# A change to a kernel

A Trainium2 kernel in raw Bass. Each change is traced through the code before it is run; then its result is given, and at the end why.

## The inputs

The reference program's inputs, by name, type and shape:

~~~text
x: float32 [12500, 32]
src: int32 [400000]
dst: int32 [400000]
edge_attr_10: float32 [400000, 10]
edge_attr_3: float32 [400000, 3]
edge_attr_32: float32 [400000, 32]
edge_weight: float32 [400000]
L1_gnn_u: float32 [1, 4]
L1_gnn_m1_g1: float32 [64]
L1_gnn_m1_b1: float32 [64]
L1_gnn_m1_w1: float32 [64, 64]
L1_gnn_m1_c1: float32 [64]
L1_gnn_m1_g2: float32 [64]
L1_gnn_m1_b2: float32 [64]
L1_gnn_m1_w2: float32 [64, 64]
L1_gnn_m1_c2: float32 [64]
L1_gnn_m1_g3: float32 [64]
L1_gnn_m1_b3: float32 [64]
L1_gnn_m1_w3: float32 [64, 64]
L1_gnn_m1_c3: float32 [64]
L1_gnn_m2_g1: float32 [96]
L1_gnn_m2_b1: float32 [96]
L1_gnn_m2_w1: float32 [96, 96]
L1_gnn_m2_c1: float32 [96]
L1_gnn_m2_g2: float32 [96]
L1_gnn_m2_b2: float32 [96]
L1_gnn_m2_w2: float32 [96, 96]
L1_gnn_m2_c2: float32 [96]
L1_gnn_m2_g3: float32 [96]
L1_gnn_m2_b3: float32 [96]
L1_gnn_m2_w3: float32 [96, 32]
L1_gnn_m2_c3: float32 [32]
L2_gnn_w: float32 [4, 32, 32]
L2_gnn_fc_w: float32 [1, 64]
L2_gnn_fc_b: float32 [1]
L2_gnn_bias: float32 [32]
L3_gnn_fc1_w1: float32 [10, 16]
L3_gnn_fc1_w2: float32 [16, 512]
L3_gnn_fc2_w1: float32 [10, 16]
L3_gnn_fc2_w2: float32 [16, 384]
~~~

## The kernel

This version passes the check below. Parts that the changes do not touch are left out, as marked.

~~~python
from contextlib import ExitStack
import numpy as np
import concourse.bass as bass
from concourse import mybir
P = 128
T = 5
SLOTS = 5
N, E, F = 12500, 400000, 32
NB = -(-N // P)
NP = NB * P
GROUPS = E // (P * T)
ITERS = GROUPS // SLOTS
# ... lines 13 to 30 left out
ONE, FULL = 1, 16
# ... lines 32 to 41 left out
def rep(ap, axis, n):
    a = ap.unsqueeze(axis)
    shape = list(a.shape)
    shape[axis] = n
    return a.broadcast_to(shape)
# ... lines 47 to 66 left out
HALF_WINDOWS = 2 * NB
HALF_P = P // 2
WIDE = F + 1
SPLIT = 100
# ... lines 71 to 86 left out
    _, n, further = half_window_of(nc, dve, m, s, GROUPS - 1)
    before = further + GROUPS - 1
# ... lines 89 to 91 left out
    before = further + g
# ... lines 93 to 105 left out
    _, n, further = half_window_of(nc, pe, m, s, g)
    before = further + g
# ... lines 108 to 110 left out
            mm = nc.tensor.matmul(m["ps"][7][:, 0:width], hot[:, t * P:(t + 1) * P], rows[:, t, :],
                                  start=t == 0, stop=t == T - 1)
# ... lines 113 to 154 left out
def key_row_of(m, g, rows="key_rows"):
# ... lines 156 to 186 left out
                link(nc.vector.tensor_copy(before, m["ps"][5][0:GC, c:c + 1]))
# ... lines 188 to 209 left out
                nc.tensor.transpose(m["ps"][c][0:GC, 0:P], m["least"][:, cols], m["ident"][:, :])
                mm = nc.tensor.transpose(m["ps"][c][0:GC, P:2 * P], m["most"][:, cols], m["ident"][:, :])
            mm.then_inc(s["turned"], 1)
            pe.wait_ge(s["counted"], ONE + 1)
            nc.tensor.matmul(m["ps"][5][0:GC, 0:SLOTS], m["before"][0:GC, 0:GC], m["wide"][0:GC, :], start=True, stop=True)
            nc.tensor.matmul(m["ps"][6][0:GC, 0:SLOTS], m["ones"][0:GC, 0:GC], m["wide"][0:GC, :],
                             start=True, stop=True).then_inc(s["prefixed"], 1)
# ... lines 217 to 232 left out
                mm = nc.tensor.transpose(m["ps"][k][0:width, (i % 4) * P:(i % 4 + 1) * P], m["keys"][:, i * P:i * P + width],
                                         m["ident"][:, :])
# ... lines 235 to 287 left out
def stage_setup(nc, m, s):
    with nc.Block() as block:
# ... lines 290 to 300 left out
        def _(act):
            with act.Fori(0, ITERS) as i:
                for j in range(SLOTS):
                    act.wait_ge(s["attr_in"][j], 16 * (i + 1))
                    act.wait_ge(s["attr_used"][j], ONE + i)
                    nc.scalar.square(m["attr_square"][j][:, :], m["attr"][j][:, :]).then_inc(s["squared"], 1)
# ... lines 307 to 315 left out
        def _(dve):
# ... lines 317 to 321 left out
            nc.vector.tensor_scalar(m["ident"][:, :], m["ramp"][:, :], m["part"][:, :], None, ALU.is_equal)
            nc.vector.tensor_scalar(m["before"][:, :], m["ramp"][:, :], m["part"][:, :], None, ALU.is_gt)
# ... lines 324 to 330 left out
            with dve.Fori(0, ITERS) as i:
                for j in range(SLOTS):
# ... lines 333 to 336 left out
                    nc.vector.tensor_tensor(cut(m["hot_high"][j][:, :], t=T), rep(m["high"][:, cols], 2, NB),
                                            rep(m["ramp"][:, 0:NB], 1, T), ALU.is_equal).then_inc(s["hot"], 1)
# ... lines 339 to 345 left out
        def _(pe):
            pe.wait_ge(s["zero"], ONE + 1)
            for k in (1, 2):
                nc.tensor.matmul(m["ps"][k][:, 0:T * F], m["zeros"][:, :], m["zero_row"][:, 0:T * F], start=True, stop=False,
                                 skip_group_check=True)
            nc.tensor.matmul(m["ps"][3][:, 0:T * NB], m["zeros"][:, :], m["zero_row"][:, 0:T * NB], start=True, stop=False,
                             skip_group_check=True)
            with pe.Fori(0, ITERS) as i:
                for j in range(SLOTS):
# ... lines 355 to 357 left out
                        mm = nc.tensor.matmul(m["ps"][3][:, t * NB:(t + 1) * NB], m["hot_low"][j][:, t * P:(t + 1) * P],
                                              m["hot_high"][j][:, t * NB:(t + 1) * NB],
                                              start=False, stop=False, skip_group_check=True)
                    mm.then_inc(s["counted"][j], 1)
                    pe.wait_ge(s["squared"], ONE + SLOTS * i + j + 1)
                    nc.tensor.matmul(m["ps"][1][:, 0:T * F], m["ones"][:, :], m["attr"][j][:, :],
                                     start=False, stop=False, skip_group_check=True)
                    nc.tensor.matmul(m["ps"][2][:, 0:T * F], m["ones"][:, :], m["attr_square"][j][:, :],
                                     start=False, stop=False, skip_group_check=True).then_inc(s["attr_used"][j], 1)
            nc.tensor.matmul(m["ps"][3][:, 0:T * NB], m["zeros"][:, :], m["zero_row"][:, 0:T * NB], start=False, stop=True,
                             skip_group_check=True).then_inc(s["histogram"], 1)
# ... lines 369 to 376 left out
    def at(self, i, n):
        return self.per * i + n
# ... lines 379 to 406 left out
            mm = nc.tensor.matmul(m["ps"][2 + t // 4][:, t % 4 * P:(t % 4 + 1) * P], m["hot_low"][n][:, t * P:(t + 1) * P],
                                  m["ident_half"][:, :], start=True, stop=True)
# ... lines 409 to 430 left out
            mm = nc.tensor.matmul(m["ps"][COUNT_BANK][:, wide], m["hot_low"][n][:, tile], m["hot_high"][n][:, wide],
                                  start=False, stop=False, skip_group_check=True)
# ... lines 433 to 445 left out
def stage_convolve(nc, m, s):
    W = F + 1
# ... lines 448 to 455 left out
            mm = nc.tensor.matmul(m["ps"][0][32 * q:32 * q + 2 * K16, 0:QE], m["w_hidden"][rows, :], m["emb"][j][rows, :], start=True, stop=True)
# ... lines 457 to 464 left out
    with nc.Block() as block:
        @block.vector
        def _(dve):
# ... lines 468 to 475 left out
            left = m["tmp"][:, :].rearrange("p (b f) -> p b f", f=F)
            split = m["x_split"][:, :].rearrange("p (b w) -> p b w", w=SPLIT)
# ... lines 478 to 480 left out
            for k in range(PIECES):
                piece = split[:, :, WIDE * k:WIDE * k + F]
# ... lines 483 to 485 left out
            nc.vector.nop().then_inc(s["scaled"], 1)
            link(nc.vector.memset(m["acc"][:, 0:HALF_WINDOWS * W], 0.0))
            link(nc.vector.tensor_copy(m["ps"][RAMP_BANK][:, 0:P], m["ramp"][:, :]))
# ... lines 489 to 495 left out
            def sums(i, j):
# ... lines 497 to 499 left out
                nc.vector.nop().then_inc(s["used"][j], 1)
# ... lines 501 to 517 left out
        def _(act):
# ... lines 519 to 524 left out
            for turn in (2, 3):
                act.wait_ge(s["to_root"], ONE + turn)
                nc.scalar.activation(m["root"][:, :], m["root"][:, :], ACT.Sqrt).then_inc(s["rooted"], 1)
# ... lines 528 to 530 left out
        def _(pe):
            pe.wait_ge(s["scaled_hidden"], ONE + 2)
            nc.tensor.matmul(m["ps"][COUNT_BANK][:, 0:T * NB], m["ident"][:, :], m["base"][:, :], start=True, stop=False,
                             skip_group_check=True)
# ... lines 535 to 545 left out
        def _(sp):
# ... lines 547 to 549 left out
            sp.wait_ge(s["scaled"], ONE + 1)
            sp.dma_start(m["split_table"].rearrange("(b p) w -> p b w", p=P),
                         m["x_split"][:, :].rearrange("p (b w) -> p b w", w=SPLIT)).then_inc(s["stored"], 16)
            def load(i, j):
                g = SLOTS * i + j
                sp.wait_ge(s["used"][j], ONE + i)
# ... lines 556 to 587 left out
        def _(pool):
            pool.wait_ge(s["stored"], 16)
            with pool.Fori(0, ITERS) as i:
                for j in range(SLOTS):
                    pool.wait_ge(s["indexed"][j], 16 * (i + 1))
                    pool.wait_ge(s["used"][j], ONE + i)
# ... lines 594 to 599 left out
H = 64
# ... lines 601 to 616 left out
def stage_bases(nc, m, s):
# ... lines 618 to 620 left out
    with nc.Block() as block:
        @block.vector
        def _(dve):
# ... lines 624 to 631 left out
            nc.vector.nop().then_inc(s["spanned"], 1)
            dve.wait_ge(s["prefixed"], ONE + 1)
            link(nc.vector.tensor_copy(total, m["ps"][1][:, 0:NB]))
# ... lines 635 to 643 left out
            link(nc.vector.tensor_tensor(at, at, m["ps"][0][:, 0:NB], ALU.add))
# ... lines 645 to 651 left out
            nc.tensor.matmul(m["ps"][0][:, 0:NB], m["before"][:, :], m["spans"][:, :], start=True, stop=True)
            nc.tensor.matmul(m["ps"][1][:, 0:NB], m["ones"][:, :], m["spans"][:, :], start=True, stop=True).then_inc(s["prefixed"], 1)
def stage_edges_first(nc, m, s):
# ... lines 655 to 658 left out
    with nc.Block() as block:
        @block.sync
        def _(sp):
            sp.dma_start(m["x_table"].rearrange("(b p) f -> p b f", p=P), x).then_inc(s["stored"], 16)
            for k, name in enumerate(("m1_w1", "m1_c1", "m1_g1", "m1_b1")):
                sp.dma_start(m["sb_" + name][:, :], m[name]).then_inc(s["weights"], 16)
# ... lines 665 to 694 left out
        def _(dve):
# ... lines 696 to 704 left out
                nc.vector.tensor_copy(row[:, 0:F], m["ps"][0][0:1, k * F:(k + 1) * F])
# ... lines 706 to 709 left out
            dve.wait_ge(s["weights"], 64)
            norm_columns(nc, dve, link, s, 1, m["bn"], E, m["sb_m1_g1"][:, :], m["sb_m1_b1"][:, :], C2)
            nc.vector.tensor_scalar(m["w"][0:C2, 0:H], m["sb_m1_w1"][:, :], m["bn"][0:C2, 2:3], None, ALU.mult).then_inc(s["folded"], 1)
            dve.wait_ge(s["shifted"], ONE + 1)
            link(nc.vector.tensor_tensor(m["bias"][0:H, 0:1], m["sb_m1_c1"][:, :], m["ps"][0][0:H, 0:1], ALU.add))
            nc.vector.tensor_scalar(m["bias"][0:H, 1:2], m["bias"][0:H, 0:1], SLOPE, None, ALU.mult).then_inc(s["biased"], 1)
# ... lines 716 to 721 left out
            def bend(i, j):
# ... lines 723 to 725 left out
                dve.wait_ge(s["lifted"], ONE + g + 1)
                dve.wait_ge(s["a1_out"][j], FULL + 16 * i)
                a1 = m["a1"][j]
# ... lines 729 to 734 left out
                nc.vector.bn_stats(m["stats"][:, bass.ds(g * 12 + 6, 6)], a1[:, 512:]).then_inc(s["counted"], 1)
# ... lines 736 to 741 left out
        def _(act):
            roots_act(nc, act, s, 1, m["bn"][0:C2, 1:2])
            act.wait_ge(s["biased"], ONE + 1)
            with act.Fori(0, ITERS) as i:
                for j in range(SLOTS):
                    g = SLOTS * i + j
                    act.wait_ge(s["multiplied"], ONE + g + 1)
                    nc.scalar.activation(m["lift"][j % 2][:, :], product(), ACT.Identity, bias=m["bias"][0:H, 1:2],
                                         scale=SLOPE).then_inc(s["lifted"], 1)
                    act.wait_ge(s["a1_made"], ONE + g + 1)
                    act.dma_start(m["a1_dram"][bass.ds(g, 1)].rearrange("g h e -> (g h) e"), m["a1"][j][:, :]).then_inc(s["a1_out"][j], 16)
# ... lines 753 to 757 left out
        def _(pe):
            pe.wait_ge(s["node_sums"], ONE + 1)
            nc.tensor.matmul(m["ps"][0][:, 0:C2], m["ones"][:, :], m["sums"][:, :], start=True, stop=True).then_inc(s["totals"], 1)
            pe.wait_ge(s["rowed"], ONE + 1)
            for k in range(2):
                mm = nc.tensor.matmul(m["ps"][0][0:C2, k:k + 1], m["total_row"][0:1, k * C2:(k + 1) * C2], m["ones"][0:1, 0:1],
                                      start=True, stop=True)
            mm.then_inc(s["columns"], 1)
            pe.wait_ge(s["folded"], ONE + 1)
            nc.tensor.matmul(m["ps"][0][0:H, 0:1], m["sb_m1_w1"][:, :], m["bn"][0:C2, 3:4], start=True, stop=True).then_inc(s["shifted"], 1)
            pe.wait_ge(s["biased"], ONE + 1)
# ... lines 769 to 775 left out
                    mm = nc.tensor.transpose(to, m["rows"][j][:, t * C2:(t + 1) * C2], m["ident"][:, :])
# ... lines 777 to 783 left out
                nc.tensor.matmul(m["ps"][4][0:H, :], m["w"][0:C2, 0:H], flipped[:, 0:512], start=True, stop=True)
                nc.tensor.matmul(m["ps"][5][0:H, 0:P], m["w"][0:C2, 0:H], flipped[:, 512:],
                                 start=True, stop=True).then_inc(s["multiplied"], 1)
# ... lines 787 to 791 left out
HEADS = 4
XA = F + HEADS
# ... lines 794 to 813 left out
PRODUCT_BANKS = (0, 1, 2, 3, 6)
SECOND_AHEAD = 3
def stage_edges_second(nc, m, s):
    W = H + 1
    bank = lambda j: m["ps"][PRODUCT_BANKS[j]][:, 0:T * H]
    pieces = lambda j: m["pieces"][j][:, :].rearrange("p (t k w) -> p t k w", t=T, k=PIECES)
    piece = lambda j, k: pieces(j)[:, :, k, 0:H]
    there = lambda i, j, ahead: not isinstance(i, int) or 0 <= SLOTS * i + j + ahead < GROUPS
    at = lambda i, j, ahead: (i + (j + ahead) // SLOTS, (j + ahead) % SLOTS)
    early = lambda i, g: isinstance(i, int) and g < SLOTS
    def in_steps(eng, step):
        for j in range(SLOTS - SECOND_AHEAD, SLOTS):
            step(-1, j)
        for j in range(SLOTS):
            step(0, j)
        with eng.Fori(1, ITERS - 1) as i:
            for j in range(SLOTS):
# ... lines 831 to 845 stand in the diff
        pe.wait_ge(s["hot_in"][j], 16 * (i + 1))
        visits_pe(nc, pe, m, s, g, j, m["pieces"][j][:, :].rearrange("p (t w) -> p t w", t=T), PIECES * W)
    def lift_act(act, i, j):
        g = SLOTS * i + j
        act.wait_ge(s["products"][j], ONE + i + 1)
        if not (isinstance(i, int) and g == 0):
            act.wait_ge(s["a2_made"], ONE + g)
        nc.scalar.activation(m["lift2"][:, :], bank(j), ACT.Copy, scale=SLOPE).then_inc(s["lifted"], 1)
    def first_piece_act(act, i, j):
        g = SLOTS * i + j
        act.wait_ge(s["a2_made"], ONE + g + 1)
        if not early(i, g):
            act.wait_ge(s["used"], ONE + g - SLOTS + 1)
        nc.scalar.copy(piece(j, 0), cut(m["rows"][j][:, :], t=T)).then_inc(s["piece"], 1)
    def square_act(act, i, j):
        g = SLOTS * i + j
        act.wait_ge(s["squares_used"], ONE + g)
        nc.scalar.square(m["ps"][5][:, 0:T * H], m["rows"][j][:, :]).then_inc(s["squared"], 1)
    def second_piece_act(act, i, j):
        act.wait_ge(s["rest"], ONE + SLOTS * i + j + 1)
        nc.scalar.copy(piece(j, 1), cut(m["rest"][:, :], t=T)).then_inc(s["second_piece"], 1)
# ... lines 867 to 875 left out
    def rest_pool(pool, i, j):
        g = SLOTS * i + j
        pool.wait_ge(s["piece"], ONE + g + 1)
        if not (isinstance(i, int) and g == 0):
            pool.wait_ge(s["split"], ONE + g)
        nc.gpsimd.tensor_tensor(cut(m["rest"][:, :], t=T), cut(m["rows"][j][:, :], t=T), piece(j, 0), ALU.subtract).then_inc(s["rest"], 1)
    def last_piece_pool(pool, i, j):
        g = SLOTS * i + j
        pool.wait_ge(s["second_piece"], ONE + g + 1)
        nc.gpsimd.tensor_tensor(piece(j, 2), cut(m["rest"][:, :], t=T), piece(j, 1), ALU.subtract).then_inc(s["split"], 1)
# ... lines 886 to 889 left out
    def bend_dve(dve, i, j):
        g = SLOTS * i + j
        dve.wait_ge(s["lifted"], ONE + g + 1)
        if not early(i, g):
            dve.wait_ge(s["split"], ONE + g - SLOTS + 1)
        nc.vector.tensor_tensor(m["rows"][j][:, :], bank(j), m["lift2"][:, :], ALU.max).then_inc(s["a2_made"], 1)
    def squares_dve(dve, i, j):
        g = SLOTS * i + j
        dve.wait_ge(s["squared"], ONE + g + 1)
        dve.wait_ge(s["squares_used"], ONE + g)
        nc.vector.tensor_tensor(m["square_acc"][:, :], m["square_acc"][:, :], m["ps"][5][:, 0:T * H], ALU.add).then_inc(s["squares_used"], 1)
    def step_dve(dve, i, j):
        if there(i, j, 2):
            bend_dve(dve, *at(i, j, 2))
        if there(i, j, 1):
            squares_dve(dve, *at(i, j, 1))
        if there(i, j, 0):
# ... lines 907 to 913 stand in the diff
    with nc.Block() as block:
        @block.sync
        def _(sp):
            for name in ("m1_w2", "m1_g2", "m1_b2"):
                sp.dma_start(m["sb_" + name][:, :], m[name]).then_inc(s["weights"], 16)
            sp.dma_start(m["sb_m1_c2"][:, :], m["m1_c2"].broadcast_to([P, H])).then_inc(s["weights"], 16)
            sp.dma_start(m["keys"][:, :], m["keys_dram"]).then_inc(s["weights"], 16)
            def load(i, j):
# ... lines 922 to 932 stand in the diff
            with sp.Fori(1, SCAN + 1) as i:
                for j in range(SLOTS):
                    load(i, j)
                blank_sp(sp, m, s, i - 1)
            with sp.Fori(SCAN + 1, ITERS) as i:
                for j in range(SLOTS):
                    load(i, j)
            sp.wait_ge(s["blank_out"], 16 * SCAN)
            halves_sp(sp, m, s, W)
        @block.scalar
        def _(act):
            roots_act(nc, act, s, 1, m["a1_stats"][0:H, 1:2])
            in_steps(act, lambda i, j: step_act(act, i, j))
# ... lines 946 to 954 stand in the diff
            link(nc.vector.memset(m["acc"][:, :], 0.0))
            link(nc.vector.tensor_copy(m["ps"][RAMP_BANK][:, 0:P], m["ramp"][:, :]))
            link(nc.vector.memset(m["square_acc"][:, :], 0.0))
            for j in range(SLOTS):
                link(nc.vector.memset(m["pieces"][j][:, :], 0.0))
                link(nc.vector.memset(pieces(j)[:, :, 0, H], 1.0))
# ... lines 961 to 969 stand in the diff
            halves_dve(nc, dve, link, m, s, W)
            dve.wait_ge(s["square_totals"], ONE + 1)
            nc.vector.tensor_copy(m["square_sum"][0:H, :], m["ps"][2][0:H, 0:1])
        @block.tensor
        def _(pe):
# ... lines 975 to 980 stand in the diff
                mm = nc.tensor.matmul(m["ps"][2][0:H, 0:1], m["square_acc"][:, t * H:(t + 1) * H], m["ones"][:, 0:1],
                                      start=t == 0, stop=t == T - 1)
            mm.then_inc(s["square_totals"], 1)
        @block.gpsimd
        def _(pool):
            in_steps(pool, lambda i, j: step_pool(pool, i, j))
SLAB = 7
SLABS = NB // SLAB
assert SLABS * SLAB == NB and NCHUNKS * CHUNK == N
def stage_nodes(nc, m, s):
    W = H + 1
    SW = SLAB * P
    with nc.Block() as block:
        @block.sync
        def _(sp):
            for name in m["node_weights"]:
                sp.dma_start(m["sb_" + name][:, :], m[name]).then_inc(s["weights"], 16)
            sp.wait_ge(s["cleared"], ONE + 1)
            sp.dma_start(m["c3_row"][H:H + 1, :], m["m1_c3"]).then_inc(s["weights"], 16)
# ... lines 1000 to 1004 left out
        def _(act):
# ... lines 1006 to 1011 left out
            for layer in range(3):
                for turn in ((2, 3), (4,), (5,))[layer]:
                    act.wait_ge(s["to_root"], ONE + turn)
                    nc.scalar.activation(roots[turn - 2], roots[turn - 2], ACT.Sqrt).then_inc(s["rooted"], 1)
                act.wait_ge(s["biased"], ONE + layer + 1)
                with act.Fori(0, NCHUNKS) as c:
                    act.wait_ge(s["product"], ONE + layer * NCHUNKS + c + 1)
                    if layer < 2:
                        act.wait_ge(s["bent"], ONE + layer * NCHUNKS + c)
                        nc.scalar.activation(m["node_lift"][:, :], m["ps"][0][0:W96, 0:CHUNK], ACT.Identity,
                                             bias=m["bias96"][0:W96, :]).then_inc(s["lifted"], 1)
                    else:
                        nc.scalar.activation(m["x_turned"][:, bass.ds(c * CHUNK, CHUNK)], m["ps"][0][0:F, 0:CHUNK],
                                             ACT.Identity, bias=m["bias96"][0:F, :]).then_inc(s["lifted"], 1)
            act.wait_ge(s["lifted"], ONE + 3 * NCHUNKS)
# ... lines 1027 to 1029 left out
            act.wait_ge(s["to_root"], ONE + 6)
            nc.scalar.activation(m["root"][:, :], m["root"][:, :], ACT.Sqrt).then_inc(s["rooted"], 1)
        @block.vector
        def _(dve):
# ... lines 1034 to 1041 left out
            dve.wait_ge(s["weights"], 16 * (len(m["node_weights"]) + 1))
# ... lines 1043 to 1045 left out
            nc.vector.nop().then_inc(s["folded"], 1)
# ... lines 1047 to 1072 left out
            nc.vector.nop().then_inc(s["folded"], 1)
            for layer in range(3):
                wide = W96 if layer < 2 else F
                dve.wait_ge(s["shifted"], ONE + layer + 1)
                c_in = (m["sb_m2_c1"], m["sb_m2_c2"], m["sb_m2_c3"])[layer]
                nc.vector.tensor_tensor(m["bias96"][0:wide, :], m["ps"][6][0:wide, 0:1], c_in[:, :], ALU.add).then_inc(s["biased"], 1)
                if layer == 2:
                    break
                with dve.Fori(0, NCHUNKS) as c:
                    n = layer * NCHUNKS + c
                    dve.wait_ge(s["lifted"], ONE + n + 1)
# ... lines 1084 to 1093 left out
                nc.vector.nop().then_inc(s["folded"], 1)
# ... lines 1095 to 1097 left out
                nc.vector.tensor_tensor(here, here, m["ps"][1][:, 0:SLAB * F], ALU.add).then_inc(s["added"], 1)
# ... lines 1099 to 1102 left out
        def _(pe):
            pe.wait_ge(s["summed"], ONE + 1)
            nc.tensor.matmul(m["ps"][0][0:H, 0:1], m["sums"][:, 0:H], m["ones"][:, 0:1], start=True, stop=True).then_inc(s["totals"], 1)
            pe.wait_ge(s["folded"], ONE + 1)
            nc.tensor.matmul(m["ps"][0][0:W, 0:H], m["fold3"][:, :], m["sb_m1_w3"][:, :], start=True, stop=True).then_inc(s["w3_made"], 1)
# ... lines 1108 to 1114 left out
                    nc.tensor.transpose(m["ps"][b // 4][0:W, cols], m["acc_slab"][:, b * W:(b + 1) * W], m["ident"][:, :])
                    mm = nc.tensor.transpose(m["ps"][2 + b // 4][0:F, cols], m["x_slab"][:, b * F:(b + 1) * F], m["ident"][:, :])
# ... lines 1117 to 1120 left out
                nc.tensor.matmul(m["ps"][4][0:H, :], m["w3"][0:W, :], m["acc_turned"][0:W, 0:512], start=True, stop=True)
                nc.tensor.matmul(m["ps"][5][0:H, 0:SW - 512], m["w3"][0:W, :], m["acc_turned"][0:W, 512:],
                                 start=True, stop=True).then_inc(s["agged"], 1)
            for layer in range(3):
                wide = W96 if layer < 2 else F
                pe.wait_ge(s["folded"], ONE + layer + 2)
                if layer == 0:
                    nc.tensor.matmul(m["ps"][6][0:wide, 0:1], m["sb_m2_w1a"][:, :], m["bn_agg"][0:H, 3:4], start=True, stop=False)
                    mm = nc.tensor.matmul(m["ps"][6][0:wide, 0:1], m["sb_m2_w1x"][:, :], m["bn_x"][0:F, 3:4], start=False, stop=True)
                else:
                    w = (m["sb_m2_w2"], m["sb_m2_w3"])[layer - 1]
                    mm = nc.tensor.matmul(m["ps"][6][0:wide, 0:1], w[:, :], m["bn_h"][0:W96, 3:4], start=True, stop=True)
                mm.then_inc(s["shifted"], 1)
                with pe.Fori(0, NCHUNKS) as c:
                    cols = bass.ds(c * CHUNK, CHUNK)
                    pe.wait_ge(s["lifted"], ONE + layer * NCHUNKS + c)
# ... lines 1137 to 1151 left out
PIECES = 3
def stage_attention_tables(nc, m, s):
    with nc.Block() as block:
        @block.sync
        def _(sp):
            sp.dma_start(m["sb_w_out"][:, :], m["att_w_out"]).then_inc(s["weights"], 16)
            sp.dma_start(m["sb_fc"][:, :], m["att_fc"]).then_inc(s["weights"], 16)
            sp.dma_start(m["sb_fc_b"][:, :], m["att_fc_b"].broadcast_to([P, 1])).then_inc(s["weights"], 16)
# ... lines 1160 to 1163 left out
            left = m["left"]
            sp.dma_start(left[0:HALF_P, NB * XA:HALF_WINDOWS * XA], left[HALF_P:P, 0:NB * XA]).then_inc(s["halves_in"], 16)
            sp.dma_start(left[HALF_P:P, NB * XA:(HALF_WINDOWS - 1) * XA], left[0:HALF_P, XA:NB * XA]).then_inc(s["halves_in"], 16)
# ... lines 1167 to 1174 left out
        def _(pe):
            pe.wait_ge(s["weights"], 48)
# ... lines 1177 to 1216 left out
        def _(dve):
            link = Chain(dve, s["step"])
            left = m["left"][:, :].rearrange("p (b c) -> p b c", c=XA)
# ... lines 1220 to 1223 left out
            dve.wait_ge(s["weights"], 48)
# ... lines 1225 to 1232 left out
            nc.vector.nop().then_inc(s["own_done"], 1)
# ... lines 1234 to 1241 left out
            nc.vector.nop().then_inc(s["last_made"], 1)
# ... lines 1243 to 1251 left out
            nc.vector.nop().then_inc(s["carried"], 1)
# ... lines 1253 to 1258 left out
            nc.vector.nop().then_inc(s["keyed"], 1)
# ... lines 1260 to 1268 left out
            rest = m["left"][:, :].rearrange("p (b c) -> p b c", c=XA)
            pieces = m["row_pieces"][:, :].rearrange("p (b k c) -> p b k c", k=PIECES, c=XA)
# ... lines 1271 to 1274 left out
def stage_attention_scatter(nc, m, s):
# ... lines 1276 to 1297 left out
    def own_pe(pe, i, j):
# ... lines 1299 to 1304 left out
        for t in range(T):
            mm = nc.tensor.matmul(owned(j, t), m["hot_turned"][j][:, t * P:(t + 1) * P], of_window(first), start=t % 3 == 0, stop=True,
                                  skip_group_check=True)
        mm.then_inc(s["owned"], 1)
        with pe.If(n > 1), pe.Fori(1, n) as k:
            w = nc.s_assert_within(first + k, 0, HALF_WINDOWS - 1, skip_runtime_bounds_check_because="visits end in the last window")
            turn_spare_pe(nc, pe, m, s, further, k, spare_bank)
            for t in range(T):
                mm = nc.tensor.matmul(owned(j, t), m["turned_more"][:, t * P:(t + 1) * P], of_window(w), start=False, stop=True,
                                      skip_group_check=True)
            mm.then_inc(s["more_owned"], 1)
    with nc.Block() as block:
# ... lines 1317 to 1344 left out
        def _(dve):
            nc.vector.tensor_copy(m["ident_half"][:, :], m["ident"][:, :]).then_inc(s["halved"], 1)
# ... lines 1347 to 1371 left out
def stage_attention_weigh(nc, m, s):
# ... lines 1373 to 1383 left out
    def tops_dve(dve, i, j):
# ... lines 1385 to 1403 left out
        ins.then_inc(s["shifted"], 1)
# ... lines 1405 to 1414 left out
    with nc.Block() as block:
# ... lines 1416 to 1448 left out
        def _(act):
# ... lines 1450 to 1452 left out
            def turn(i, j):
                n = VSLOTS * i + j
                act.wait_ge(s["shifted"], ONE + n + 1)
# ... lines 1456 to 1477 left out
        def _(dve):
            def sums(i, j):
                sums_dve(dve, i, j)
                nc.vector.nop().then_inc(s["rows_free"][j], 1)
# ... lines 1482 to 1566 left out
def stage_attention_unite(nc, m, s):
    W = HF + HEADS
# ... lines 1569 to 1709 left out
def stage_directions(nc, m, s):
    with nc.Block() as block:
# ... lines 1712 to 1743 left out
        def _(dve):
# ... lines 1745 to 1756 left out
            left = m["squared"][:, 0:HALF_WINDOWS * F].rearrange("p (b e w) -> p b e w", e=4, w=U8)
            link(nc.vector.tensor_copy(m["squared"][:, 0:NB * F], m["tmp"][:, :]))
            dve.wait_ge(s["halves_in"], 32)
            for k in range(PIECES):
                piece = m["x_pieces"][:, :].rearrange("p (b e k w) -> p b e k w", e=4, k=PIECES, w=U8)[:, :, :, k, :]
                piece, rest = (v.rearrange("p b e w -> p (b e) w") for v in (piece, left))
# ... lines 1763 to 1793 left out
def stage_tensor_product(nc, m, s):
    W = F
# ... lines 1796 to 1806 left out
    pieces = lambda j: m["pieces"][j][:, :].rearrange("p (t e) -> p t e", t=T)
    piece = lambda j, k: pieces(j)[:, :, k * W:(k + 1) * W]
# ... lines 1809 to 1812 left out
    def at(i, j, off):
        return i + (j + off) // SLOTS, (j + off) % SLOTS
    def tile_of(j, k, off):
        return (k + (j + off) // SLOTS) % ROUNDS
    def there(i, j, off):
        return not isinstance(i, int) or 0 <= SLOTS * i + j + off < GROUPS
# ... lines 1819 to 1872 left out
    def pool_pieces(pool, i, j):
        g = SLOTS * i + j
        pool.wait_ge(s["piece"], ONE + g + 1)
        rest = cut(m["rest"][:, :], t=T)
# ... lines 1877 to 1879 left out
    def pool_prepare(pool, i, j, k, turn):
# ... lines 1881 to 1887 left out
        nc.gpsimd.tensor_tensor(part, u[:, :, 0:3, K16:2 * K16], rep(r, 3, K16), ALU.mult).then_inc(s["multiplied"], 1)
        nc.gpsimd.tensor_tensor(u[:, :, 0:3, 0:K16], rep(u[:, :, 3, K16:2 * K16], 2, 3), rep(r, 3, K16), ALU.mult).then_inc(s["multiplied"], 1)
# ... lines 1890 to 1901 left out
    def act_first_piece(act, i, j):
        act.wait_ge(s["edge_rows"], ONE + SLOTS * i + j + 1)
        nc.scalar.copy(piece(j, 0), cut(m["rows"][j][:, :], t=T)[:, :, U8:ST]).then_inc(s["piece"], 1)
    def act_second_piece(act, i, j):
        act.wait_ge(s["rest"], ONE + SLOTS * i + j + 1)
        nc.scalar.copy(piece(j, 1), cut(m["rest"][:, :], t=T)).then_inc(s["second_piece"], 1)
# ... lines 1908 to 1940 left out
    def dve_join(dve, i, j):
# ... lines 1942 to 1944 left out
        nc.vector.tensor_reduce(m["u"][:, :].rearrange("p (b w) -> p b w", w=F)[:, :, K16 + U8:F],
                                m["ps"][0][:, 0:T * OWN].rearrange("p (b k w) -> p b w k", k=PIECES, w=U8), AX.X, ALU.add).then_inc(s["joined"], 1)
# ... lines 1947 to 1950 left out
    def dve_first(dve, i, j, half):
# ... lines 1952 to 1954 left out
        for pair in range(2):
            dve.wait_ge(s["brackets"], ONE + CHUNKS * (SLOTS * i + j) + 2 * half + pair + 1)
            nc.vector.tensor_tensor(m["first"][2 * half + pair][:, :].rearrange("p (k e) -> p k e", k=2), bank_pair(4 + 2 * pair, width),
                                    rep(m["h1"][j][:, columns(half)], 1, 2), ALU.mult).then_inc(s["weighted"], 1)
# ... lines 1959 to 1965 left out
    def dve_totals(dve, i, j, k):
# ... lines 1967 to 1973 left out
        nc.vector.tensor_tensor(along, out[:, :, 1:4, 0:K16], rep(r, 3, K16), ALU.mult).then_inc(s["along"], 1)
        nc.vector.tensor_tensor(vectors, rep(out[:, :, 0, K16:K16 + U8], 2, 3), rep(r, 3, U8), ALU.mult).then_inc(s["vector_parts"], 1)
# ... lines 1976 to 1987 left out
    def dve_rows(dve, i, j):
# ... lines 1989 to 1992 left out
        nc.vector.tensor_tensor(rows[:, :, K16:ST].rearrange("p t (w c) -> p t c w", c=3),
                                m["vectors"][:, :].rearrange("p (t c w) -> p t c w", t=T, c=3),
                                rep(rows[:, :, 0:U8], 2, 3), ALU.mult).then_inc(s["edge_rows"], 1)
# ... lines 1996 to 2130 left out
    def pe_first_visit(pe, i, j):
        g = SLOTS * i + j
        pe.wait_ge(s["split"], ONE + g + 1)
# ... lines 2134 to 2136 left out
        pe_product(sums_at(0), pieces(j), m["hot_half"][j]).then_inc(s["first_summed"], 1)
    def pe_further_visits(pe, i, j, n):
        with pe.If(n > 1):
# ... lines 2140 to 2144 left out
            with pe.Fori(1, visits) as k:
                pe.wait_ge(s["more_hot"], ONE + further + k)
                pe_product(sums_at(1), pieces(j), m["onehot_more"]).then_inc(s["summed"], 1)
                pe.wait_ge(s["added"], ONE + further + k)
    def pe_own(pe, i, j, k, first):
# ... lines 2150 to 2155 left out
        for t in range(T):
            mm = nc.tensor.matmul(owned(t), turned_tile(j, k)[:, t * P:(t + 1) * P], of_block(first), start=t == 0, stop=True,
                                  skip_group_check=True)
        mm.then_inc(s["owned"], 1)
    def pe_own_further(pe, i, j, n):
        g = SLOTS * i + j
        of_block = lambda b: m["x_pieces"][:, bass.ds(b * OWN, OWN)]
        with pe.If(n > 1):
            begin, visits, further = half_window_of(nc, pe, m, s, g)
            with pe.Fori(1, visits) as k:
                b = nc.s_assert_within(begin + k, 0, HALF_WINDOWS - 1, skip_runtime_bounds_check_because="visits end in the last window")
                turn_spare_pe(nc, pe, m, s, further, k, spare_bank)
                for t in range(T):
                    mm = nc.tensor.matmul(owned(t), m["turned_more"][:, t * P:(t + 1) * P], of_block(b), start=False, stop=True,
                                          skip_group_check=True)
# ... lines 2171 to 2202 left out
    with nc.Block() as block:
# ... lines 2204 to 2251 left out
        def _(dve):
# ... lines 2253 to 2278 left out
            nc.vector.nop().then_inc(s["finished"], 1)
# ... lines 2280 to 2295 left out
def build(nc, d):
    with ExitStack() as ctx:
# ... lines 2298 to 2311 left out
        def sb(name, cols, dt=F32, parts=P, into=None):
            t = (into or ctx).enter_context(nc.sbuf_tensor(f"{name}_{nc.next_id()}", [parts, cols], dt))
            m[name] = t
            return t
# ... lines 2316 to 2354 left out
        with ExitStack() as scope:
# ... lines 2356 to 2362 left out
            with ExitStack() as inner:
# ... lines 2364 to 2368 left out
                m["attr_square"] = [inner.enter_context(nc.sbuf_tensor(f"attr_square{j}", [P, T * F], F32)) for j in range(SLOTS)]
                stage_setup(nc, m, sems("setup", "going squared step zero loaded x_loaded iota hot histogram", "counted attr_in attr_used"))
            with ExitStack() as inner:
                sb("spans", NB, into=inner); sb("span_quotient", NB, I32, into=inner); sb("span_total", NB, into=inner)
                m["base_sum"] = [inner.enter_context(nc.sbuf_tensor(f"base_sum{k}", [P, NB], F32)) for k in range(2)]
                stage_bases(nc, m, sems("bases", "step spanned prefixed"))
            def rank_tiles(into, n):
                for name, cols, dt in (("hot_low", T * P, BF16), ("hot_high", T * NB, BF16), ("equal", T * P, BF16), ("src_row", T * P, I32)):
                    m[name] = [into.enter_context(nc.sbuf_tensor(f"{name}_{nc.next_id()}", [P, cols], dt)) for k in range(n)]
            with ExitStack() as turns:
                hot_tiles(turns, BF16)
                with ExitStack() as inner:
# ... lines 2381 to 2383 left out
                    stage_windows(nc, m, sems("window", "loaded step extremes turned counted prefixed tabled stored"))
                with ExitStack() as inner:
                    sb("firsts_int", GROUPS, I32, into=inner); sb("firsts", GROUPS, into=inner); sb("odd", GROUPS, into=inner)
                    sb("turn_words", GROUPS, I32, parts=1, into=inner); sb("row_first", GROUPS, I32, parts=1, into=inner); sb("row_visits", GROUPS, I32, parts=1, into=inner)
                    sb("rows_turned", full_rows(COLS)[1] * 4 * P, into=inner)
                    stage_keys(nc, m, sems("keys", "loaded step keyed worded stored turned copied key_out"))
                with ExitStack() as inner:
                    m["rows"] = [inner.enter_context(nc.sbuf_tensor(f"rows{j}", [P, T * SPLIT], BF16)) for j in range(SLOTS)]
                    m["index"] = [inner.enter_context(nc.sbuf_tensor(f"index{j}", [P, T], I32)) for j in range(SLOTS)]
                    m["emb"] = [inner.enter_context(nc.sbuf_tensor(f"emb{j}", [P, QE], F32)) for j in range(SLOTS)]
                    m["layer"] = [inner.enter_context(nc.sbuf_tensor(f"layer{j}", [P, QE], F32)) for j in range(SLOTS)]
                    sb("acc_moved", NB * (F + 1), into=inner)
                    m["key_row"] = [m["acc_moved"][:, j * T * P:(j + 1) * T * P] for j in range(SLOTS)]
                    m["hot_turned"] = [inner.enter_context(nc.sbuf_tensor(f"hot_turned{j}", [P, T * P], BF16)) for j in range(SLOTS)]
                    sb("w_hidden", 2 * K16, into=inner); sb("x_split", NB * SPLIT, BF16, into=inner); sb("joined", WIDE, into=inner)
                    rank_tiles(inner, RANKED[0])
                    stage_convolve(nc, m, sems("conv", RANK_SEMS + " to_root rooted going going_sp step cleared scaled gained stored windows first_hot more_hot summed added all_added halves_in "
                                               "weights_in scaled_hidden bent", "gathered indexed used emb_in hidden hidden_out key_in hot_turned hot_out turned_out src_row_in"))
            with ExitStack() as inner:
                def slots(name, cols, dt=F32, parts=P):
                    m[name] = [inner.enter_context(nc.sbuf_tensor(f"{name}_{nc.next_id()}", [parts, cols], dt))
                               for _ in range(SLOTS)]
                slots("rows", T * C2); slots("index", T, I32); slots("a1", T * P, parts=H)
                m["lift"] = [inner.enter_context(nc.sbuf_tensor(f"lift{j}", [H, T * P], F32)) for j in range(2)]
                m["flipped"] = [inner.enter_context(nc.sbuf_tensor(f"flipped{k}", [C2, T * P], F32)) for k in range(2)]
                rank_tiles(inner, RANKED[1])
                sb("stats", GROUPS * 12, parts=H, into=inner)
                sb("bn", 8, into=inner); sb("bias", 2, into=inner); sb("sums", C2, into=inner); sb("total_row", 2 * C2, into=inner)
# ... lines 2412 to 2423 stand in the diff
                          m2_g1x=[F, 1], m2_b1x=[F, 1], m2_w1x=[F, W96], m2_c1=[W96, 1], m2_g2=[W96, 1], m2_b2=[W96, 1],
                          m2_w2=[W96, W96], m2_c2=[W96, 1], m2_g3=[W96, 1], m2_b3=[W96, 1], m2_w3=[W96, F], m2_c3=[F, 1])
            m["node_weights"] = tuple(shapes)
            for name, (parts, cols) in shapes.items():
                sb("sb_" + name, cols, parts=parts, into=inner)
            sb("h", NP, parts=W96, into=inner); sb("x_turned", NP, parts=F, into=inner)
            m["acc_slab"] = m["tmp"][:, 0:SLAB * (H + 1)]; m["x_slab"] = m["tmp"][:, 512:512 + SLAB * F]
            sb("acc_turned", SLAB * P, into=inner); m["out_slab"] = m["acc_turned"][0:F, :]; m["node_lift"] = m["acc_turned"][0:W96, 0:CHUNK]
            sb("stats", NCHUNKS * 6, into=inner); sb("stats_x", NCHUNKS * 6, into=inner)
            for name in ("bn3", "bn_agg", "bn_x", "bn_h"):
                sb(name, 8, into=inner)
            sb("fold3", H + 1, parts=H, into=inner); sb("w3", H, into=inner); sb("c3_row", H, into=inner)
            sb("wa", W96, parts=H, into=inner); sb("wx", W96, parts=F, into=inner); sb("wh", W96, parts=W96, into=inner)
            sb("bias96", 1, into=inner); sb("sums", H, into=inner); sb("no_marks", 2 * LONG, into=inner); sb("marks", 2 * NB, into=inner)
            stage_nodes(nc, m, sems("nodes", "step to_root rooted going weights cleared turned slab product bent lifted biased turned_back summed totals folded w3_made w3_out flipped agged agg_out measured shifted added unmarked marked numbered scattered"))
        whole.close()
        sb("scanned", LONG, parts=SCAN, into=attention); sb("row_keys", VT, into=attention); sb("row_sources", VT, I32, into=attention)
        sb("first_row", VT, I32, parts=1, into=attention)
        for name in ("tops", "totals", "factors"):
            sb(name, VT * HEADS, into=attention)
        with ExitStack() as scope:
            sb("row_pieces", HALF_WINDOWS * PIECES * XA, BF16, into=scope);
            with ExitStack() as inner:
                sb("sb_w_out", HEADS * F, parts=F, into=inner); sb("sb_fc", 2, parts=F, into=inner); sb("sb_fc_b", 1, into=inner)
                sb("vectors", 2 * HEADS, parts=F, into=inner); sb("x_slab", SLAB * F, into=inner); sb("x_turned_slab", SLAB * P, parts=F, into=inner)
                sb("u_own", NB * HEADS, into=inner); sb("left", HALF_WINDOWS * XA, into=inner); sb("mark_rows", 2 * LONG, parts=SCAN, into=inner)
                sb("scan_tmp", LONG, parts=SCAN, into=inner); sb("carry_row", 2 * P, parts=1, into=inner); sb("carry", 1, parts=SCAN, into=inner)
                sb("first_blocks", STRIPS, I32, parts=SCAN, into=inner); sb("first_wide", VT, I32, into=inner); sb("wide_floats", VT, into=inner)
                stage_attention_tables(nc, m, sems(
                    "tables", "weights stored step vectors_made vectors_out slab flipped going turned logits logits_out own_done marked halves_in "
                    "last_made last_turned carried carry_turned keyed keys_turned"))
            with ExitStack() as inner:
                sb("turned_more", T * P, BF16, into=inner)
                m["hot_turned"] = [inner.enter_context(nc.sbuf_tensor(f"hot_turned_{nc.next_id()}", [P, T * P], BF16)) for k in range(SLOTS)]
                hot_tiles(inner, BF16, 0); sb("hot_spare", T * P, BF16, into=inner); sb("ident_half", P, BF16, into=inner)
                m["rows"] = [inner.enter_context(nc.sbuf_tensor(f"rows_{nc.next_id()}", [P, T * XA], F32)) for j in range(SLOTS)]
                m["place_now"] = [inner.enter_context(nc.sbuf_tensor(f"place_now_{nc.next_id()}", [P, T], I32)) for j in range(SLOTS)]
                stage_attention_scatter(nc, m, sems("att_scatter", "loaded halved going going_dve going_pool windows owned joined more_owned spare_hot spare_turned spare_out",
                                                    "turned_in place_now scattered"))
        with ExitStack() as inner:
# ... lines 2464 to 2466 left out
            stage_attention_weigh(nc, m, sems("att_weigh", "going_pool most sums owned bent topped shifted exped weighed pool_weighed totalled summed",
                                              "row_in own_in source_now rows_free vec_out"))
        with ExitStack() as inner:
# ... lines 2470 to 2474 left out
            stage_attention_tops(nc, m, sems("att_tops", "step turned edged edges_turned rowed edges_back fallen turned_back made"))
        with ExitStack() as inner:
            W = HF + HEADS
# ... lines 2478 to 2481 left out
            stage_attention_unite(nc, m, sems("att_unite", "to_root rooted weights step going going_sp slab turned flipped result result_out windows numbered scaled summed added",
                                              "vec_in"))
        attention.close()
        with ExitStack() as scope:
# ... lines 2486 to 2490 left out
            with ExitStack() as inner:
# ... lines 2492 to 2494 left out
                stage_directions(nc, m, sems("dirs", "halves_in aimed loaded placed weights stored step cleared permuted to_root rooted"))
            with ExitStack() as inner:
# ... lines 2497 to 2504 left out
                m["second"] = [inner.enter_context(nc.sbuf_tensor(f"second{p}", [P, 2 * T * P], F32)) for p in range(2)]
# ... lines 2506 to 2511 left out
                m["pieces"] = [inner.enter_context(nc.sbuf_tensor(f"pieces{j}", [P, T * PIECES * F], BF16)) for j in range(SLOTS)]
# ... lines 2513 to 2559 left out
_INTERNAL = dict(sorted_pairs=((E, 2), I32), x_table=((NP, F), F32), window_dram=((GROUPS, 1), I32),
                 a1_dram=((GROUPS, H, T * P), F32), xa_table=((NP, XA), F32), u_firsts=((E + NP, HEADS), F32),
# ... lines 2562 to 2575 left out
~~~

## The check

Each version is built for the chip and then run in the instruction-level simulator with its race detector on. The run must end, and the outputs must be finite and agree with the reference within bounds. A version can fail by a data race, a semaphore race, a deadlock, NaN or inf, wrong values, a read of memory that it has not written, or a refusal by the build. The simulator fills memory that was never written with NaN and refuses most reads of bytes that still belong to an earlier tile.

## Change 1, to the kernel above

~~~diff
--- before.py
+++ after.py
@@ -831,15 +831,23 @@
                 step(i, j)
         for j in range(SLOTS):
             step(ITERS - 1, j)
+    rows_of = lambda j: slice(j % 2 * H, j % 2 * H + H)
     def products_pe(pe, i, j):
         g = SLOTS * i + j
-        pe.wait_ge(s["a1_in"][j], 16 * (i + 1))
+        side = [j, j + 1] if j + 1 < SLOTS else [j]
+        for k in side:
+            pe.wait_ge(s["a1_in"][k], 16 * (i + 1))
         if not early(i, g):
-            pe.wait_ge(s["a2_made"], ONE + g - SLOTS + 1)
+            pe.wait_ge(s["a2_made"], ONE + g + len(side) - SLOTS)
         pe.sem_inc(s["going"], 1)
+        for k in side:
+            nc.tensor.matmul(bank(k), m["bias_ones"][:, :], m["bias_rows"][:, :], start=True, stop=False, skip_group_check=True)
         for t in range(T):
-            mm = nc.tensor.matmul(bank(j)[:, t * H:(t + 1) * H], m["a1"][j][0:W, t * P:(t + 1) * P], m["w"][0:W, 0:H], start=True, stop=True)
-        mm.then_inc(s["products"][j], 1)
+            for k in side:
+                mm = nc.tensor.matmul(bank(k)[:, t * H:(t + 1) * H], m["a1"][j // 2][rows_of(k), t * P:(t + 1) * P], m["w"][rows_of(k), 0:H],
+                                      start=False, stop=True, skip_group_check=True)
+                if t == T - 1:
+                    mm.then_inc(s["products"][k], 1)
     def sums_pe(pe, i, j):
         g = SLOTS * i + j
         pe.wait_ge(s["split"], ONE + g + 1)
@@ -907,7 +915,7 @@
             split_visits_dve(nc, dve, m, s, SLOTS * i + j, m["acc"], W)
             nc.vector.nop().then_inc(s["used"], 1)
     def step_pe(pe, i, j):
-        if there(i, j, 3):
+        if there(i, j, 3) and at(i, j, 3)[1] % 2 == 0:
             products_pe(pe, *at(i, j, 3))
         if there(i, j, 0):
             sums_pe(pe, i, j)
@@ -922,11 +930,12 @@
                 g = SLOTS * i + j
                 if not (isinstance(i, int) and i == 0):
                     sp.wait_ge(s["products"][j], ONE + i)
-                sp.dma_start(m["a1"][j][0:H, :], m["a1_dram"][bass.ds(g, 1)].rearrange("g h e -> (g h) e")).then_inc(s["a1_in"][j], 16)
+                sp.dma_start(m["a1"][j // 2][rows_of(j), :], m["a1_dram"][bass.ds(g, 1)].rearrange("g h e -> (g h) e")).then_inc(s["a1_in"][j], 16)
                 if not (isinstance(i, int) and i == 0):
                     sp.wait_ge(s["used"], ONE + g - SLOTS + 1)
                 sp.dma_start(m["onehot"][j][:, :], m["hot_dram"][bass.ds(g, 1)].rearrange("g p e -> (g p) e")).then_inc(s["hot_in"][j], 16)
-            sp.wait_ge(s["unit_rows"], ONE + 1)
+            sp.wait_ge(s["scaled"], ONE + 1)
+            sp.dma_start(m["w"][H:2 * H, 0:H], m["w"][0:H, 0:H]).then_inc(s["repeated"], 16)
             for j in range(SLOTS):
                 load(0, j)
             sp.wait_ge(s["blanked"], ONE + 2)
@@ -946,9 +955,6 @@
         @block.vector
         def _(dve):
             link = Chain(dve, s["step"])
-            for j in range(SLOTS):
-                link(nc.vector.memset(m["a1"][j][H:H + 1, :], 1.0))
-            nc.vector.nop().then_inc(s["unit_rows"], 1)
             blank = m["blank"][:, :].rearrange("p (e c) -> p e c", c=XA)
             nc.vector.memset(blank[:, :, 0:F], 0.0).then_inc(s["blanked"], 1)
             nc.vector.memset(blank[:, :, F:XA], -BIG).then_inc(s["blanked"], 1)
@@ -961,9 +967,23 @@
             dve.wait_ge(s["weights"], 80)
             norm_columns(nc, dve, link, s, 1, m["a1_stats"], None, m["sb_m1_g2"][:, :], m["sb_m1_b2"][:, :], H)
             link(nc.vector.tensor_scalar(m["w"][0:H, 0:H], m["sb_m1_w2"][:, :], m["a1_stats"][0:H, 2:3], None, ALU.mult))
+            nc.vector.nop().then_inc(s["scaled"], 1)
             nc.vector.tensor_copy(m["wide_shift"][0:H, :], m["a1_stats"][0:H, 3:4].broadcast_to([H, P])).then_inc(s["folded"], 1)
             dve.wait_ge(s["shifted"], ONE + 1)
-            link(nc.vector.tensor_tensor(m["w"][H:H + 1, 0:H], m["sb_m1_c2"][H:H + 1, :], m["ps"][0][H:H + 1, 0:H], ALU.add))
+            left, cut_off, own_row = (m["bias_work"][:, k * H:(k + 1) * H] for k in range(3))
+            piece_now = m["bias_piece"][:, :]
+            bias_rows = m["bias_rows"][:, :].rearrange("p (t h) -> p t h", t=T)
+            link(nc.vector.tensor_tensor(left, m["sb_m1_c2"][0:32, :], m["ps"][0][0:32, 0:H], ALU.add))
+            for k in range(PIECES):
+                link(nc.vector.tensor_copy(piece_now, left))
+                link(nc.vector.tensor_copy(cut_off, piece_now))
+                link(nc.vector.tensor_tensor(left, left, cut_off, ALU.subtract))
+                if k == 0:
+                    link(nc.vector.tensor_scalar(own_row, cut_off, m["ident"][0:32, k:k + 1], None, ALU.mult))
+                else:
+                    link(nc.vector.scalar_tensor_tensor(own_row, cut_off, m["ident"][0:32, k:k + 1], own_row, ALU.mult, ALU.add))
+            link(nc.vector.tensor_copy(bias_rows, rep(own_row, 1, T)))
+            link(nc.vector.memset(m["bias_ones"][:, :], 1.0))
             nc.vector.nop().then_inc(s["biased"], 1)
             in_steps(dve, lambda i, j: step_dve(dve, i, j))
             sums_done(nc, dve, m, s, "gained")
@@ -975,6 +995,7 @@
             pe.wait_ge(s["folded"], ONE + 1)
             nc.tensor.matmul(m["ps"][0][:, 0:H], m["wide_shift"][0:H, :], m["sb_m1_w2"][:, :], start=True, stop=True).then_inc(s["shifted"], 1)
             pe.wait_ge(s["biased"], ONE + 1)
+            pe.wait_ge(s["repeated"], ONE + 16)
             in_steps(pe, lambda i, j: step_pe(pe, i, j))
             pe.wait_ge(s["squares_used"], ONE + GROUPS)
             for t in range(T):
@@ -2412,12 +2433,15 @@
                 stage_edges_first(nc, m, sems("first", RANK_SEMS + " step to_root rooted going stored weights node_sums totals rowed columns folded shifted biased multiplied flipped lifted a1_made counted", "gathered indexed turned attr_in a1_out src_row_in"))
             ranking.close()
             with ExitStack() as inner:
-                slots("rows", T * H); slots("pieces", T * PIECES * (H + 1), BF16); slots("a1", T * P, parts=H + 1)
+                slots("rows", T * H); slots("pieces", T * PIECES * (H + 1), BF16)
+                m["a1"] = [inner.enter_context(nc.sbuf_tensor(f"a1_{nc.next_id()}", [P, T * P], F32)) for _ in range(3)]
+                sb("bias_work", 3 * H, parts=32, into=inner); sb("bias_piece", H, BF16, parts=32, into=inner)
+                sb("bias_rows", T * H, BF16, parts=32, into=inner); sb("bias_ones", P, BF16, parts=32, into=inner)
                 sb("square_acc", T * H, into=inner); sb("lift2", T * H, into=inner); sb("rest", T * H, into=inner); sb("joined", H + 1, into=inner)
                 hot_tiles(inner, BF16); sb("wide_shift", P, into=inner); sb("acc_moved", NB * (H + 1), into=inner)
                 sb("blank", STRIPS * SPAN * XA, into=inner)
                 stage_edges_second(nc, m, sems(
-                    "second", "step to_root rooted weights folded shifted biased lifted a2_made piece rest second_piece split used squared squares_used square_totals unit_rows "
+                    "second", "step to_root rooted weights folded shifted scaled repeated biased lifted a2_made piece rest second_piece split used squared squares_used square_totals "
                     "windows more_hot summed added gained going all_added halves_in blanked blank_out", "products a1_in hot_in"))
         with ExitStack() as inner:
             shapes = dict(m1_w3=[H, H], m1_g3=[H, 1], m1_b3=[H, 1], m2_g1a=[H, 1], m2_b1a=[H, 1], m2_w1a=[H, W96],
~~~

### Trace

1. The hunks, in order.
 - `products_pe`: groups go in pairs (`side`). A K=32 bias matmul opens each bank, then K=64 matmuls on rows 0:64 or 64:128 follow. It touches banks 0,1,2,3,6, `a1_in`, `a2_made`, `products`, `going`.
 - `step_pe`: calls `products_pe` only for even slots.
 - `load`: a1 goes to `m["a1"][j // 2][rows_of(j), :]`. SP waits `scaled`, then copies `w[0:64]` to `w[64:128]`, incrementing `repeated` by 16.
 - DVE: unit-row memsets and `unit_rows` go. `scaled` is added, and the bias is split into three bf16 pieces in `bias_rows`, with `bias_ones`.
 - PE: waits `repeated` at `ONE + 16`.
 - Allocation: three `[P, 640]` a1 tiles, small bias tiles, changed semaphore names.

2. Which pairs run? ITERS = 400000/640/5 = 125 and GROUPS = 625. Prologue steps: (-1,2) gives (0,0), so groups 0,1. (-1,3) gives slot 1 and is skipped. (-1,4) gives groups 2,3. (0,0) skips slot 3, (0,1) gives group 4, and (0,2) gives (1,0), groups 5,6. In a middle trip, j=1 gives slot 4, j=2 the next slots 0,1, and j=4 the next slots 2,3. In the last trip j=1 gives group 624, and `there` stops the others. Each group is made once.

3. Is a bank overwritten while it is read? For groups 5,6 the wait is `ONE + 5 + 2 - 5` = ONE+2, so bends 0 and 1 have finished. Each bend follows its `lifted`, so the ACT read of that bank is finished too. For group 9 alone the wait is ONE+5, the bend of group 4. The first five groups skip the wait through `early`, and `biased` orders them after the DVE read of bank 0.

4. Could pairing close a circle? At PE step g the pair is g+3, g+4 and needs the bend of g-1. That needs products of g-1, issued at step g-4 or earlier. SP must load a1 for g+4, behind the hot load of g+3, which waits for `used` of g-2. That comes from DVE step g-2, whose first work is the bend of g, and products of g are already issued. PE's `sums_pe` for g-2 is also past. At (0,2), bends 0 and 1 lie in DVE steps (-1,3) and (-1,4). No circle appears.

5. Can a half of a1 be reloaded too soon? Slots 0,1 share tile 0, slots 2,3 tile 1, slot 4 tile 2, rows 0:64 and 64:128. The reload waits `products[j]` at ONE+i, incremented by the t=4 matmul of that slot, the last reader of that half. The other half lies on other partitions. Both `a1_in` waits precede the pair, and the next DMA on one of these semaphores starts only after the product that consumed the previous one, so increments do not mix.

6. Does accumulation hold? The bias matmul has `start=True` over all 320 columns of its own bank, clears that bank's bits and sets the written columns. Later matmuls with `start=False` then add, five times on disjoint 64-column ranges. 320 fp32 = 1280 B fits the 2 KiB bank. `start=True` in bank 1 leaves bank 0's bits alone.

7. Row tiles and banks. The K=64 streams of slots 0 and 1 go to different banks, as do 2 and 3. The bias matmul for slot 1 comes from rows 0:32 into bank 1, and the first rows 64:128 matmul also writes bank 1. Could they write at once? The Trainium skill's PSUM page calls two row tiles of one tiling mode in one bank × quadrant a collision. Between them stands the k=0, t=0 matmul on rows 0:64, which shares rows 0:32 with the bias. The skill's TensorE page states that MATMULs start and end in program order, so the rows 64:128 matmul starts only after that one, which must itself follow the bias through the shared rows. That spaces the streams, though no semaphore does. This stays a residual risk.

8. Is the bias right? Shift matmul output covers all 128 partitions, and `sb_m1_c2` is broadcast to P rows, so reading rows 0:32 is written data. Each pass rounds to bf16, widens it, subtracts it, and puts piece k on partition k through column k of `ident`. For k=0 `own_row` is fully written before it is read. Rows 3 to 31 are zero, and the ones matmul sums three pieces. `link` covers each dependence. bf16 operands with an fp32 PSUM output are legal, and all inputs start in quadrant 0.

9. Is the second half of `w` ready? `scaled` follows the linked write of `w[0:64]`, SP waits it, and PE waits `repeated`. The declared height of `w` is left out; the `sb` default is P. The SP wait on `scaled` comes after its five weight DMAs (80), so DVE can reach it. Dropping `unit_rows` removes only an order against memsets that are gone.

10. Can `repeated` reach `ONE + 16` = 17? It is incremented once by 16, so it needs a start value of 1. `attr_used`, a compute semaphore, starts at 1: it is waited at `ONE + i` with i = 0. `a1_out` starts at 16. Printed load waits such as `weights` at 80 and `a1_in` at 16*(i+1) carry no ONE and would hold with a start of 0 or, with whole increments of 16, of 1. The body of `sems` is left out. A new name that takes the ordinary start of 1 reaches 17 exactly; a start of 0 would hang PE. The printed lines do not settle this, and every ordinary name shows a start of ONE.

11. `going` is now incremented 375 times instead of 625. Does anything count it? Printed loads, bends, pieces and squares do not wait on it. Lines 867 to 875 and 886 to 889 are left out, as are the visit helpers, so no printed line depends on the count.

12. Space: the a1 tiles fall from 5×2560 = 12800 B to 7680 B. The additions are 768+128+640+256 = 1792 B, so the total shrinks.

13. Weighing: data order, bank reuse and values close. The riskiest access is the rows 64:128 matmul into a bank just opened from rows 0:32, closed by the intervening rows 0:64 matmul and in-order starts. The hang at `ONE + 16` is the other open possibility. The forecast is a pass, with a hang at that wait as the main alternative.

Verdict before the run: it passes the check (chance of passing: 66 in 100).

### Result

The version deadlocked.

~~~text
DeadlockException: Deadlock detected!
simulate(): machine quiescent with 12 timeline(s) still parked — deadlock:
  The program has branches, so an instruction said to be still to come may never run.
  Core 0: PE is stuck at I-6190 (EventSemaphore, just before kernel.py:844): second_repeated (Sem107) is 16 and must be >= 17. Everything found on this core that adds to it has run; SP I-4505 (DMACopy, kernel.py:938) is the last in program order.
  Core 0: PL is stuck at I-7127 (TensorTensor, kernel.py:889): second_piece (Sem111) is 1 and must be >= 2. ACT I-4710 (TensorCopy, kernel.py:867) would add 1, but comes 1 instruction after I-4708, where ACT is stuck; 14 more instructions would add to it.
  Core 0: ACT is stuck at I-4708 (Activation, kernel.py:861): second_products0 (Sem129) is 1 and must be >= 2. PE I-6202 (Matmul
~~~

## Trying a fix

Step 10 found this fault: PE's `pe.wait_ge(s["repeated"], ONE + 16)` demands 17, while `second_repeated` holds 16 after its only increment, SP's DMA, has run. It therefore started at 0. The wait must ask for 16, as the `weights` waits do.

~~~diff
--- before.py
+++ after.py
@@ -996,5 +996,5 @@
             nc.tensor.matmul(m["ps"][0][:, 0:H], m["wide_shift"][0:H, :], m["sb_m1_w2"][:, :], start=True, stop=True).then_inc(s["shifted"], 1)
             pe.wait_ge(s["biased"], ONE + 1)
-            pe.wait_ge(s["repeated"], ONE + 16)
+            pe.wait_ge(s["repeated"], 16)
             in_steps(pe, lambda i, j: step_pe(pe, i, j))
             pe.wait_ge(s["squares_used"], ONE + GROUPS)
~~~

With a start of 0 and one increment of 16, a wait for 16 passes exactly when the copy of `w` has landed, so PE goes on and feeds ACT. No space or other count changes. The product loop was not reached, so its pairing, bank reuse and the bias opened from rows 0:32 before rows 64:128 write the same bank are untested. Those are the main remaining risks; a pass is more likely. Chance of passing: 82 in 100.

The patched version passed the check.

The run confirms that the start was 0 and that 16 is reached, and that the rest of the pairing passes the check; the patched version was not run on a chip. The patch cures the fault: PE still waits for the whole copy, and no order, overlap or part of the change is given up. The pass does not prove the spacing of the row tiles in bank 1.

## Why change 1 failed

The deciding rule: a wait above a semaphore's start plus all its increments is never met; `repeated` started at 0 and its only increment adds 16, below `ONE + 16`. The Trainium skill's DMA page says that a DMA semaphore must be 0 at its first DMA use and is waited for at multiples of 16. Before the change, PE waited here on `biased` alone, which the Vector engine increments, so `ONE` fitted.

A chip would be harmed too: a completed DMA adds 16 in all, so from 0 the wait is never met and the run would hang (not run).

The trace in hindsight. Step 10 found the alternative, "a start of 0 would hang PE", then leaned on "every ordinary name shows a start of ONE" by analogy with `attr_used`, which a matmul increments. It had itself noted that DMA waits such as `weights` at 80 carry no `ONE`. `stored` at 16, `halves_in` at 32 and `blank_out` at `16 * SCAN` say the same, and `a1_out` is waited for at `FULL + 16 * i`, again a multiple of 16. No other printed wait on a DMA semaphore adds `ONE`.

Its remark that such waits would also hold from a start of 1 rests on its own condition of whole increments of 16. The DMA page says that on the chip the increment arrives in parts, so from 1 a wait for 80 could pass with one part missing.

Step 7 concludes more than its premises give: program order of the starts and ends of matmuls does not by itself show that writes from two row tiles into bank 1 are kept apart.

To carry over. When a change adds a semaphore that a DMA increments, compare its wait with the waits on the kernel's other DMA semaphores and compute start plus all increments. An offset that belongs to compute semaphores puts the wait above that total when the DMA semaphore starts at 0 and no further increment follows.
